# A change to a kernel

A Trainium2 kernel in raw Bass. Each change is traced through the code before it is run; then its result is given, and at the end why.

## The inputs

From the reference program:

~~~python
kernel_name = 'mk_conv_seq_d2_conv_nchw128_6e939a'
~~~

The reference program's inputs, by name, type and shape:

~~~text
x: float32 [4, 128, 64, 64]
L0_conv_ln1_w: float32 [128]
L0_conv_ln1_b: float32 [128]
L0_conv_qkv_w: float32 [384, 128]
L0_conv_proj_w: float32 [128, 128]
L0_conv_proj_b: float32 [128]
L0_conv_ln2_w: float32 [128]
L0_conv_ln2_b: float32 [128]
L0_conv_fc1_w: float32 [256, 128]
L0_conv_fc1_b: float32 [256]
L0_conv_fc2_w: float32 [128, 256]
L0_conv_fc2_b: float32 [128]
L1_conv_conv_w: float32 [128, 128, 3, 3]
L1_conv_conv_b: float32 [128]
L1_conv_gn_w: float32 [128]
L1_conv_gn_b: float32 [128]
L1_conv_in_proj_w: float32 [64, 16]
L1_conv_conv1d_w: float32 [32, 1, 4]
L1_conv_conv1d_b: float32 [32]
L1_conv_x_proj_w: float32 [33, 32]
L1_conv_dt_proj_w: float32 [32, 1]
L1_conv_dt_proj_b: float32 [32]
L1_conv_A_log: float32 [32, 16]
L1_conv_D: float32 [32]
L1_conv_out_proj_w: float32 [16, 32]
~~~

## The kernel

This version passes the check below. Parts that the changes do not touch are left out, as marked.

~~~python
from contextlib import ExitStack
import numpy as np
import concourse.bass as bass
from concourse import mybir
F32 = mybir.dt.float32
F16 = mybir.dt.float16
BF16 = mybir.dt.bfloat16
ALU = mybir.AluOpType
ACT = mybir.ActivationFunctionType
AX = mybir.AxisListType
C = 128
HEADS, HD = 4, 32
SIDE = 64
PAD = SIDE + 2
N = SIDE * SIDE
TC = 512
NCH = N // TC
ROWS = TC // SIDE
NJ = HEADS * NCH
# ... lines 20 to 22 left out
NB = 8
GROUPS_J = 6
# ... lines 25 to 35 left out
def consumed(J, u):
    last = (u + NB) // 3 + 1 if u < NB else GROUPS_J + (u - NB) // 3 + 1
    return J * GROUPS_J + last
START = 1
TWO = 2
L, F, E, ST_N, DCONV = 8, 16, 32, 16, 4
RB = 4
NM = N // TC
SLOTS = 11
# ... lines 45 to 53 stand in the diff
RAW = {"conv1d": 256, "dt_row": 128}
def build(nc, x_in, consts_in, raw_in, out, B):
    at, pos, raw_at, raw_pos = {}, 0, {}, 0
    for k, width in WIDTHS.items():
        at[k] = pos
# ... lines 59 to 62 left out
    with ExitStack() as ctx:
        sb = lambda name, shape, dt=F32: ctx.enter_context(nc.sbuf_tensor(name, shape, dt))
        sems = lambda names: [ctx.enter_context(nc.semaphore("s_" + name)) for name in names.split()]
# ... lines 66 to 73 left out
        def take(shape, dt=F32):
            size = int(np.prod(shape)) // (1 if dt == F32 else 2)
            assert used[0] + size <= ARENA, (used[0] + size, ARENA)
            a = arena[:, used[0]:used[0] + size]
            used[0] += size
            if dt != F32:
                a = a.bitcast(dt)
            if len(shape) == 2:
                a = a.rearrange("p (a b) -> p a b", a=shape[0])
            elif len(shape) == 3:
                a = a.rearrange("p (a b c) -> p a b c", a=shape[0], b=shape[1])
            return a
# ... lines 86 to 90 left out
        acc = take([2, 1024])
        osb, lns, rcp = take([TC]), take([TC]), take([TC])
        onrm = take([TC])[0:96, :]
        mx, cneg = take([TILES]), take([4])
        chi, clo = take([128], F16)[0:4, :], take([128], F16)[0:4, :]
        pcur = take([128])[0:96, :]
        used[0] = at_p
        xc, sq, rstd, z, xln = (take([2, TC]) for _ in range(5))
        lnv = take([TC])
        at_final = used[0]
        used[0] = 0
        xln2, hid = take([N]), take([4, TC])
        used[0] = 0
# ... lines 104 to 111 stand in the diff
        prod, cb = take([2, RB * ST_N]), take([2 * RB])
        gs, gsums = take([8]), take([NM])
        used[0] = 0
        raw = take([raw_pos])
        used[0] = at_final
        fin = take([N])
        xr = x
        ps = ctx.enter_context(nc.psum_tensor("ps", [128, 8, TC], F32))
        w = lambda k: cst[:, at[k]:at[k] + WIDTHS[k]]
        vec = lambda k: cst[:, at["vecs"] + VECS.index(k):at["vecs"] + VECS.index(k) + 1]
        s_cst, s_raw, s_x0, s_x, s_out = sems("cst raw x0 x out")
        s_prep, s_fill = sems("prep fill")
        s_mean, s_xc, s_sq, s_var, s_ln, s_rstd, s_z, s_xln = sems("mean xc sq var ln rstd z xln")
        s_qk, s_q1, s_q2, s_v, s_v1 = sems("qk q1 q2 v v1")
        s_sm, s_red, s_cneg, s_ct, s_chi, s_clo, s_cdma = sems("sm red cneg ct chi clo cdma")
        s_st, s_p32, s_pair, s_acc, s_pv, s_oev = sems("st p32 pair acc pv oev")
# ... lines 128 to 135 stand in the diff
        MEAN, VAR, QK, VB = 0, 1, 2, 6
        ST, SM, OB, TB = 0, 4, 6, 7
        FC1, FC2 = 2, 6
        YB, BB = 4, 5
        BANK = {"conv": 6, "turn": 7, "x0": 6, "x1": 7, "z0": 6, "z1": 7, "d0": 6, "d1": 7, "c": 6, "y0": 7,
                "u0": 6, "u1": 7, "y1": 6, "o": 7}
# ... lines 142 to 144 left out
        def front_read(M, what):
            return TWO + M * len(FRONT) + FRONT.index(what) + 1
        def back_read(M, what):
            return TWO + (M + 2) * len(BACK) + BACK.index(what) + 1
        def slot(t, par):
            return {1: 8, 4: 9, 5: 10}[t] if par and t in (1, 4, 5) else t
# ... lines 151 to 193 left out
        def heads(eng, body):
            body(0, 0, True, True, True)
            for h in range(HEADS):
                lo, hi = max(h * NCH, 1), min((h + 1) * NCH, NJ - 2)
# ... lines 198 to 202 left out
        def _(pe):
            def mean(i, L):
                pe.wait_ge(s_xc, START + L)
                nc.tensor.matmul(ps[:, MEAN, :], w("mean"), x[:, ds(i * TC, TC)],
                                 start=True, stop=True).then_inc(s_mean, 1)
            def var(par, L):
                pe.wait_ge(s_sq, L + 1)
                pe.wait_ge(s_ln, START + L)
                nc.tensor.matmul(ps[:, VAR, :], w("mean"), sq[:, par, :],
                                 start=True, stop=True).then_inc(s_var, 1)
            def project(par, K, which):
                for h in range(HEADS):
                    k = h + (HEADS if which == "wk" else 0)
                    pe.wait_ge(s_q2, K + k + 1)
# ... lines 217 to 223 stand in the diff
            pe.sem_inc(s_sum, 3)
            pe.sem_inc(s_bw, len(BACK))
            pe.sem_inc(s_fc2, TWO - START)
            with pe.Fori(0, B) as b:
                pe.wait_ge(s_x0, (b + 1) * 16)
# ... lines 229 to 231 left out
                def qkv(i, par, more):
# ... lines 233 to 241 left out
                    pe.wait_ge(s_v1, START + b * NCH + i)
                    for t in range(4):
                        mm = nc.tensor.matmul(ps[:, VB, 128 * t:128 * t + 128], xln[:, par, 128 * t:128 * t + 128],
                                              w("wv"), start=True, stop=True)
                    mm.then_inc(s_v, 1)
# ... lines 247 to 252 left out
                def scores(j, u, head):
# ... lines 254 to 257 left out
                    for t in range(2):
                        mm = nc.tensor.matmul(ps[:, ST + 2 * (u % 2) + t, :],
# ... lines 260 to 262 left out
                def pv_round(j, h, r):
# ... lines 264 to 274 left out
                    mm = nc.tensor.matmul(ps[96:128, OB, :], w("ones"), acc[:, g % 2, TC * (r % 2):TC * (r % 2) + TC],
# ... lines 276 to 334 left out
                def fc1(i, par):
                    G = G0 + i
                    pe.wait_ge(s_xln, L2 + i + 1)
                    pe.wait_ge(s_gelu, 2 * G + START)
                    for n in range(2):
                        nc.tensor.matmul(ps[:, FC1 + 2 * par + n, :], w("w1")[:, 128 * n:128 * n + 128],
                                         xln2[:, ds(i * TC, TC)], start=True, stop=True).then_inc(s_fc1, 1)
                fc1(0, 0)
                def mlp(i, par, more):
# ... lines 344 to 346 left out
                    pe.wait_ge(s_gelu, 2 * G + 2 + START + 2)
                    pe.wait_ge(s_x2, START + G)
                    for n in range(2):
                        mm = nc.tensor.matmul(ps[:, FC2, :], w("w2")[:, 128 * n:128 * n + 128],
                                              hid[:, 2 * par + n, :], start=(n == 0), stop=(n == 1))
# ... lines 352 to 367 stand in the diff
                    pe.wait_ge(s_br, back_read(M - 3, "o"))
                    for r in range(RB):
                        mm = nc.tensor.transpose(ps[:, BANK["turn"], 128 * r:128 * r + 128],
                                                 yc[:, 128 * r:128 * r + 128], w("ident"))
                    mm.then_inc(s_fw, 1)
                def xi_half(S, n):
                    pe.wait_ge(s_fr, front_read(M0 + S, "turn"))
                    for t in range(4 * n, 4 * n + 4):
                        for r in range(RB):
                            mm = nc.tensor.matmul(ps[32 * r:32 * r + 32, BANK[f"x{n}"], 128 * (t % 4):128 * (t % 4) + 128],
                                                  w("xi")[:, 32 * t:32 * t + 32], yT[:, 128 * r:128 * r + 128],
                                                  start=True, stop=True)
                    mm.then_inc(s_fw, 1)
                def z_pair(S, n):
                    pe.wait_ge(s_fr, front_read(M0 + S, f"x{n}"))
                    for r in range(2):
                        rows = ps[:, BANK[f"z{n}"], :].rearrange("p (t r e) -> p t r e", t=L, r=2)[:, :, r, :]
                        mm = nc.tensor.matmul(rows, yT[:, 256 * n + 128 * r:256 * n + 128 * r + 128],
                                              w("z").rearrange("p (t e) -> p t e", t=L), start=True, stop=True)
                    mm.then_inc(s_fw, 1)
                def dt_half(S, par, n):
                    pe.wait_ge(s_fr, front_read(M0 + S, f"z{n}"))
                    nc.tensor.matmul(ps[:, BANK[f"d{n}"], :], w("dt"), xcT[:, par, TC * n:TC * n + TC],
                                     start=True, stop=True).then_inc(s_fw, 1)
                def bc_columns(S, par, bank, lo):
                    some = w("bc").rearrange("p (r k) -> p r k", r=RB)[:, :, lo:lo + ST_N]
                    for t in range(L):
                        mm = nc.tensor.matmul(ps[:, bank, 64 * t:64 * t + 64].rearrange("p (r n) -> p r n", r=RB),
                                              xcT[:, par, 128 * t:128 * t + 128], some, start=True, stop=True)
                    return mm
                def c_columns(S, par):
                    pe.wait_ge(s_fr, front_read(M0 + S, "d0"))
                    bc_columns(S, par, BANK["c"], ST_N).then_inc(s_fw, 1)
                def b_columns(S, par):
                    pe.wait_ge(s_dbx, START + (M0 + S) * 14)
                    bc_columns(S, par, BB, 0).then_inc(s_b, 1)
                def turn_u(S, n):
                    M = M0 + S
                    if n == 0:
                        pe.wait_ge(s_u, M + 1)
                        pe.wait_ge(s_fr, front_read(M, "c"))
                    else:
                        pe.wait_ge(s_br, back_read(M - 2, "y0"))
                    for t in range(4):
                        at = TC * n + 128 * t
                        mm = nc.tensor.transpose(ps[:, BANK[f"u{n}"], 128 * t:128 * t + 128], uT[:, at:at + 128], w("ident"))
                    mm.then_inc(s_fw, 1)
                def decay_rates(S, par, t):
                    M = M0 + S
                    if t == 1:
                        pe.wait_ge(s_dt, START + M + 1)
                        pe.wait_ge(s_mul, START + M * 14)
                    else:
                        pe.wait_ge(s_add, M * 12 + 2 * (t - 1))
                    for r in range(RB):
                        mm = nc.tensor.matmul(ps[:, r, :], dtT[32 * r:32 * r + 32, par, 128 * t:128 * t + 128],
                                              negA[32 * r:32 * r + 32, :, :].rearrange("p n e -> p (n e)"),
                                              start=True, stop=True)
                        if r % 2 == 1:
                            mm.then_inc(s_da, 1)
                def direct(S, par, half):
                    M = M0 + S
                    pe.wait_ge(s_gate, 3 + 2 * M + half)
                    if half == 0:
                        pe.wait_ge(s_ucb, START + M + 1)
                    for t in range(4):
                        nc.tensor.matmul(ps[:, YB, 128 * t:128 * t + 128],
                                         xcT[:, par, TC * half + 128 * t:TC * half + 128 * t + 128], w("D"),
                                         start=(t == 0), stop=False)
# ... lines 437 to 446 stand in the diff
                    for n in range(lo, hi):
                        for at, some in runs:
                            k = len(some)
                            of = H[:, at:at + k, :].rearrange("p s (q n e) -> p s q n e", q=RB, n=ST_N)[:, :, :, n, :]
# ... lines 451 to 465 stand in the diff
                    if has_front:
                        pe.wait_ge(s_fr, front_read(M + 2, "u0" if n else "d1"))
                    pe.wait_ge(s_br, back_read(M - 1, "o"))
                    for t in range(4):
                        at = TC * n + 128 * t
                        mm = nc.tensor.transpose(ps[:, BANK[f"y{n}"], 128 * t:128 * t + 128], ymc[:, at:at + 128], w("ident"))
                    mm.then_inc(s_bw, 1)
                def out_project(S, has_front):
                    M = M0 + S
                    pe.wait_ge(s_br, back_read(M, "y1"))
                    if has_front:
                        pe.wait_ge(s_fr, front_read(M + 2, "u1"))
                    rows = ps[:, BANK["o"], :].rearrange("p (r t f) -> p r t f", r=RB, t=L)
                    for t in range(L):
                        mm = nc.tensor.matmul(rows[:, :, t, :], ymT[:, 128 * t:128 * t + 128],
# ... lines 481 to 487 stand in the diff
                for n in range(2):
                    z_pair(0, n)
                for n in range(2):
                    dt_half(0, 0, n)
                c_columns(0, 0)
                b_columns(0, 0)
                for n in range(2):
                    turn_u(0, n)
                decay_rates(0, 0, 1)
                def scan_block(S, par, first, last):
# ... lines 498 to 556 stand in the diff
                nc.tensor.matmul(ps[:, GB, 0:NM], w("group"), gsums[:, :], start=True, stop=True).then_inc(s_gmm, 1)
                pe.wait_ge(s_gsq, b + 1)
                nc.tensor.matmul(ps[:, GB, 0:1], w("group"), gs[:, 2:3], start=True, stop=True).then_inc(s_gvv, 1)
        @block.scalar
        def _(act):
            def square(par, L):
                act.wait_ge(s_xc, START + L + 1)
                nc.scalar.activation(sq[:, par, :], xc[:, par, :], ACT.Square).then_inc(s_sq, 1)
            def inverse_deviation(par, L):
                act.wait_ge(s_var, L + 1)
                nc.scalar.activation(lnv[:, :], ps[:, VAR, :], ACT.Ln, bias=vec("eps")).then_inc(s_ln, 1)
                act.wait_ge(s_ln, START + L + 1)
                nc.scalar.activation(rstd[:, par, :], lnv[:, :], ACT.Exp, scale=-0.5).then_inc(s_rstd, 1)
            act.wait_ge(s_cst, 16)
            for q in (s_ln, s_oev, s_gelu, s_v1):
                act.sem_inc(q, START)
            act.sem_inc(s_gelu, 2)
# ... lines 574 to 580 stand in the diff
                square(0, L0)
                inverse_deviation(0, L0)
                def qkv(i, par, more):
                    L = L0 + i
# ... lines 585 to 634 left out
                def mlp(i, par, more):
                    G = b * NCH + i
                    act.wait_ge(s_fc2, START + G)
                    for n in range(2):
                        act.wait_ge(s_fc1, 2 * G + n + 1)
                        nc.scalar.activation(hid[:, 2 * par + n, :], ps[:, FC1 + 2 * par + n, :], ACT.Gelu,
                                             bias=vec(f"fc1_b{n}")).then_inc(s_gelu, 1)
                chunks(act, mlp)
                M0 = b * NM
                def front(S, what):
                    act.wait_ge(s_fw, (M0 + S) * len(FRONT) + FRONT.index(what) + 1)
                    return ps[:, BANK[what], :]
                def conv_rows(S):
                    act.wait_ge(s_dt, START + M0 + S)
                    nc.scalar.activation(yc[:, :], front(S, "conv"), ACT.Identity, bias=vec("conv_b")).then_inc(s_fr, 1)
                def turned_rows(S):
                    nc.scalar.activation(yT[:, :], front(S, "turn"), ACT.Copy).then_inc(s_fr, 1)
                def silus(S, par):
                    for n in range(2):
                        nc.scalar.activation(xcT[:, par, TC * n:TC * n + TC], front(S, f"x{n}"), ACT.Silu,
                                             bias=vec("conv1d_b")).then_inc(s_fr, 1)
                    if not (isinstance(S, int) and S < 4):
                        act.wait_ge(s_gate, 2 * (M0 + S) - 3)
                    for n in range(2):
                        to = gates_of(S).rearrange("p (t x) -> p t x", t=L)[:, :, 64 * n:64 * n + 64]
# ... lines 660 to 673 stand in the diff
                def c_rows(S, par):
                    act.wait_ge(s_hc, 14 * (M0 + S) + 1)
                    nc.scalar.activation(csb[:, par, :], front(S, "c"), ACT.Copy).then_inc(s_fr, 1)
                def u_rows(S, par):
                    for n in range(2):
                        nc.scalar.activation(us[:, par, TC * n:TC * n + TC], front(S, f"u{n}"), ACT.Copy).then_inc(s_fr, 1)
                def decays(S, t):
                    for pair in range(2):
                        act.wait_ge(s_da, (M0 + S) * 14 + 2 * (t - 1) + pair + 1)
                        nc.scalar.activation(decay(pair), decay(pair), ACT.Exp).then_inc(s_ex, 1)
                def back(S, what):
                    act.wait_ge(s_bw, len(BACK) + (M0 + S) * len(BACK) + BACK.index(what) + 1)
                    return ps[:, BANK[what], :]
                def gated_rows(S, n):
                    nc.scalar.activation(ymT[:, TC * n:TC * n + TC], back(S, f"y{n}"), ACT.Copy).then_inc(s_br, 1)
                def out_rows(S):
                    nc.scalar.activation(xr[:, ds(S * TC, TC)], back(S, "o"), ACT.Copy,
                                         accum_out=gsums[:, ds(S, 1)]).then_inc(s_br, 1)
# ... lines 692 to 698 stand in the diff
                decays(0, 1)
                def scan_block(S, par, first, last):
                    other = 1 - par
                    decays(S, 2)
                    if not last:
                        conv_rows(S + 1)
                    decays(S, 3)
                    if not last:
                        turned_rows(S + 1)
                    decays(S, 4)
                    if not last:
# ... lines 710 to 730 stand in the diff
                gated_rows(NM - 1, 1)
                out_rows(NM - 1)
                nc.scalar.preload_act_table_set("natural_log_exp_and_others")
                act.wait_ge(s_br, back_read(M0 + NM - 1, "o"))
                act.wait_ge(s_gmu, b + 1)
                nc.scalar.activation(fin[:, :], xr[:, :], ACT.Square, bias=gs[:, 1:2],
                                     accum_out=gs[:, 2:3]).then_inc(s_gsq, 1)
                act.wait_ge(s_gvv, b + 1)
                nc.scalar.activation(gs[:, 3:4], ps[:, GB, 0:1], ACT.Ln, bias=vec("eps")).then_inc(s_gln, 1)
# ... lines 740 to 742 left out
                for n in range(4):
                    nc.scalar.activation(fin[:, 1024 * n:1024 * n + 1024], xr[:, 1024 * n:1024 * n + 1024], ACT.Silu,
                                         scale=gs[:, 5:6], bias=gs[:, 6:7]).then_inc(s_gxp, 1)
        @block.vector
        def _(dve):
# ... lines 748 to 754 left out
            dve.sem_inc(s_q2, 4)
            dve.sem_inc(s_red, 2)
            dve.sem_inc(s_tbfree, 1)
            for q in (s_xc, s_on, s_x2, s_mul, s_dbx):
                dve.sem_inc(q, START)
            dve.sem_inc(s_gate, 3)
            dve.wait_ge(s_cst, 16)
            dve.wait_ge(s_raw, 16)
            r = lambda k: raw[:, raw_at[k]:raw_at[k] + RAW[k]]
# ... lines 764 to 773 stand in the diff
                normalise(0, L0)
                def qkv(i, par, more):
                    L = L0 + i
                    K = (b * NCH + i) * 2 * HEADS
                    if more:
                        centre(i + 1, 1 - par, L + 1)
                    for k in range(2 * HEADS):
# ... lines 781 to 785 left out
                        low = st[r:r + 32, ds(i * TC + h * N, TC)]
# ... lines 787 to 866 left out
                M0 = b * NM
                def inputs(S, par, t):
# ... lines 869 to 875 left out
                    for pair in range(2):
                        nc.vector.tensor_tensor(rows_n_e(states(t, par, pair)), over_n(us[:, par, :], t, pair),
                                                over_e(ps[:, BB, :], t, pair), ALU.mult).then_inc(s_dbx, 1)
                def decayed(S, par, t):
                    M = M0 + S
                    for pair in range(2):
                        dve.wait_ge(s_ex, M * 14 + 2 * (t - 1) + pair + 1)
                        if t == 1:
                            dve.wait_ge(s_dbx, START + M * 14 + pair + 1)
                        else:
                            dve.wait_ge(s_add, M * 12 + 2 * (t - 2) + pair + 1)
                        if t == L - 1:
                            dve.wait_ge(s_sum, 3 * M + 3)
                        to = decay(pair) if t < L - 1 else states(t, par, pair)
                        nc.vector.tensor_tensor(to, decay(pair), states(t - 1, par, pair), ALU.mult).then_inc(s_mul, 1)
                def added(S, par, t):
                    M = M0 + S
                    for pair in range(2):
                        dve.wait_ge(s_mul, START + M * 14 + 2 * (t - 1) + pair + 1)
                        dve.wait_ge(s_dbx, START + M * 14 + 2 * t + pair + 1)
                        to = states(t, par, pair)
                        nc.vector.tensor_tensor(to, decay(pair), to, ALU.add).then_inc(s_add, 1)
                def dots(S, par):
                    M = M0 + S
                    dve.wait_ge(s_fr, front_read(M, "c"))
                    nc.vector.tensor_tensor(prod[:, :, :], ends(csb[:, par, :]), ends(ps[:, BB, :]), ALU.mult).then_inc(s_prod, 1)
                    dve.wait_ge(s_prod, M + 1)
# ... lines 903 to 914 stand in the diff
                def scan_block(S, par, first, last):
# ... lines 916 to 928 stand in the diff
                        inputs(S + 1, other, 1)
                        dots(S + 1, other)
                mblocks(dve, scan_block)
                gate(NM - 1, 1, 0)
                gate(NM - 1, 1, 1)
                dve.wait_ge(s_gmm, b + 1)
                nc.vector.tensor_reduce(gs[:, 1:2], ps[:, GB, 0:NM], AX.X, ALU.add, negate=True).then_inc(s_gmu, 1)
                dve.wait_ge(s_grs, b + 1)
                nc.vector.tensor_scalar(gs[:, 5:6], gs[:, 4:5], vec("gn_w"), None, ALU.mult).then_inc(s_gsc2, 1)
                dve.wait_ge(s_gsc2, b + 1)
                nc.vector.scalar_tensor_tensor(out=gs[:, 6:7], in0=gs[:, 1:2], scalar=gs[:, 5:6], in1=vec("gn_b"),
                                               op0=ALU.mult, op1=ALU.add).then_inc(s_gsc, 1)
                for n in range(4):
                    dve.wait_ge(s_gxp, b * 4 + n + 1)
                    rows = fin[:, 1024 * n:1024 * n + 1024].rearrange("p (r w) -> p r w", r=16)
                    nc.vector.tensor_tensor(rows, rows,
                                            x2[:, 16 * n + 1:16 * n + 17, 1:SIDE + 1], ALU.add).then_inc(s_fin, 1)
        @block.gpsimd
        def _(pool):
            def affine(par, L, norm):
                pool.wait_ge(s_z, L + 1)
                pool.sem_inc(s_seen, 1)
                nc.gpsimd.tensor_scalar(xln[:, par, :], z[:, par, :], vec(f"ln{norm}_w"), vec(f"ln{norm}_b"),
                                        ALU.mult, ALU.add).then_inc(s_xln, 1)
            pool.wait_ge(s_cst, 16)
            pool.sem_inc(s_dt, START)
            pool.sem_inc(s_ucb, START)
# ... lines 956 to 959 left out
            with pool.Fori(0, B) as b:
# ... lines 961 to 967 left out
                def weights(j, J):
                    pool.wait_ge(s_proj, START + J)
                    pool.sem_inc(s_seen, 1)
                    nc.gpsimd.tensor_copy(pcur[:, :], w("proj")[0:96, ds((j & (NJ - NCH)) * (128 // NCH), 128)]).then_inc(s_pcur, 1)
                def attend(j, first, has_next, has_max):
# ... lines 973 to 975 left out
                    for g in range(GROUPS_J - 1):
# ... lines 977 to 979 left out
                        pool.sem_inc(s_seen, 1)
                        nc.gpsimd.tensor_tensor(acc[:, g % 2, :], p32[:, u % NB, :], p32[:, (u + 1) % NB, :],
                                                ALU.add).then_inc(s_pair, 1)
                        pool.wait_ge(s_p32, J * UNITS + u + 3)
                        pool.wait_ge(s_pair, J * (GROUPS_J - 1) + g + 1)
                        nc.gpsimd.tensor_tensor(acc[:, g % 2, :], acc[:, g % 2, :], p32[:, (u + 2) % NB, :],
                                                ALU.add).then_inc(s_acc, 1)
                    pool.wait_ge(s_p32, (J + 1) * UNITS)
                    pool.wait_ge(s_pv, J * GROUPS_J + GROUPS_J + 4)
                    pool.sem_inc(s_seen, 1)
                    nc.gpsimd.tensor_tensor(acc[:, 1, 0:TC], p32[:, (UNITS - 1) % NB, 0:TC],
                                            p32[:, (UNITS - 1) % NB, TC:2 * TC], ALU.add).then_inc(s_acc, 1)
# ... lines 992 to 1010 stand in the diff
                    pool.wait_ge(s_cb, M0 + S + 1)
                    pool.wait_ge(s_fr, front_read(M0 + S, "u1"))
                    nc.gpsimd.tensor_tensor(ucb[:, par, :].rearrange("p (t r e) -> p t r e", t=2, r=RB),
                                            ends(us[:, par, :]).rearrange("p t (r e) -> p t r e", r=RB),
                                            cb[:, :].rearrange("p (t r) -> p t r", t=2).unsqueeze(3).broadcast_to([128, 2, RB, E]),
                                            ALU.mult).then_inc(s_ucb, 1)
                def times_c(S, par, t, pair):
# ... lines 1018 to 1034 stand in the diff
                ones_of_k()
        @block.sync
        def _(sp):
            sp.dma_start(cst[:, :], consts_in).then_inc(s_cst, 16)
            sp.dma_start(raw[:, :], raw_in).then_inc(s_raw, 16)
            sp.sem_inc(s_out, START)
# ... lines 1041 to 1047 left out
            def send_rows(j, J):
                sp.wait_ge(s_clo, J + 1)
                sp.sem_inc(s_step, 1)
# ... lines 1051 to 1071 left out
def layout(inp):
# ... lines 1073 to 1089 left out
    vec = {k: L0(k) for k in ("ln1_w", "ln1_b", "ln2_w", "ln2_b", "fc2_b")}
    vec["fc1_b0"], vec["fc1_b1"] = L0("fc1_b")[:128], L0("fc1_b")[128:]
    vec["eps"] = np.full(128, EPS, np.float32)
    M = lambda k: g["L1_conv_" + k]
# ... lines 1094 to 1104 left out
    dt_col, dt_row, bc, o_w = (np.zeros((4, E, 4, n), np.float32) for n in (E, E, 2 * ST_N, F))
# ... lines 1106 to 1110 left out
    parts["dt"], parts["bc"], parts["out"] = dt_col.reshape(128, 128), bc.reshape(128, 128), o_w.reshape(128, 64)
    row = np.arange(128)
    parts["D"] = np.diag(np.tile(M("D"), 4))
    n_group = C // GROUPS * N
    parts["group"] = np.where(row[:, None] // 32 == row // 32, np.float32(1.0 / n_group), np.float32(0))
# ... lines 1116 to 1122 stand in the diff
    return join(parts, WIDTHS), join(raws, RAW)
def kernel(**inputs):
    import concourse.bacc as bacc
    from concourse.bass_utils import run_bass_kernel_spmd
    nc = bacc.Bacc("TRN2", target_bir_lowering=False, num_devices=1)
    x = np.ascontiguousarray(inputs["x"])
# ... lines 1129 to 1136 left out
~~~

## The check

Each version is built for the chip and then run in the instruction-level simulator with its race detector on. The run must end, and the outputs must be finite and agree with the reference within bounds. A version can fail by a data race, a semaphore race, a deadlock, NaN or inf, wrong values, a read of memory that it has not written, or a refusal by the build. The simulator fills memory that was never written with NaN and refuses most reads of bytes that still belong to an earlier tile.

## Change 1, to the kernel above

~~~diff
--- before.py
+++ after.py
@@ -45,9 +45,10 @@
 FRONT = ("conv", "turn", "x0", "x1", "z0", "z1", "d0", "d1", "c", "u0", "u1")
 BACK = ("y0", "y1", "o")
 STEPS = range(1, L)
+FOLDED = ST_N // 2
 GROUPS = 4
 VECS = ["ln1_w", "ln1_b", "ln2_w", "ln2_b", "fc1_b0", "fc1_b1", "fc2_b", "eps",
-        "conv_b", "gn_w", "gn_b", "conv1d_b", "dt_b"]
+        "conv_b", "gn_w", "gn_b", "conv1d_b", "dt_b", "dt_over"]
 WIDTHS = {"mean": 128, "ident": 128, "ones": 32, "wq": 384, "wk": 384, "wv": 128, "proj": 512, "spread": 128, "head_bias": 4,
           "w1": 256, "w2": 256, "vecs": len(VECS), "conv": 9 * 128, "xi": 256, "z": 256, "dt": 128, "bc": 128,
           "out": 64, "D": 128, "group": 128, "A": ST_N, "mask": E}
@@ -104,8 +105,8 @@
         H = take([SLOTS, RB * ST_N * E])
         xcT, us, dtT = (take([2, L * 128]) for _ in range(3))
         sz = take([4, L * 128])
-        vdt, mdt = take([L * 128]), take([L * 128])
-        uT, yc, yT = vdt, mdt[:, 0:TC], mdt[:, TC:2 * TC]
+        over, mdt = take([L * 128]), take([L * 128])
+        uT, yc, yT = over, mdt[:, 0:TC], mdt[:, TC:2 * TC]
         csb = take([2, L * RB * ST_N])
         ucb = take([2, 2 * 128])
         ymc, ymT = take([L * 128]), take([L * 128])
@@ -128,8 +129,8 @@
         s_lns, s_rcp, s_bc, s_on, s_pcur, s_proj, s_tbfree = sems("lns rcp bc on pcur proj tbfree")
         s_fc1, s_gelu, s_fc2, s_x2 = sems("fc1 gelu fc2 x2")
         s_fw, s_fr, s_bw, s_br = sems("fw fr bw br")
-        s_m, s_over, s_e, s_l, s_dt, s_u, s_b = sems("m over e l dt u b")
-        s_da, s_ex, s_mul, s_add, s_dbx, s_hc, s_sum = sems("da ex mul add dbx hc sum")
+        s_m, s_e, s_l, s_dt, s_u, s_b = sems("m e l dt u b")
+        s_da, s_ex, s_mul, s_add, s_dbx, s_hc, s_fold, s_sum = sems("da ex mul add dbx hc fold sum")
         s_prod, s_cb, s_ucb, s_gate = sems("prod cb ucb gate")
         s_gmm, s_gmu, s_gsq, s_gvv, s_gln, s_grs, s_gsc2, s_gsc, s_gxp, s_fin = sems("gmm gmu gsq gvv gln grs gsc2 gsc gxp fin")
         s_seen, s_step = sems("seen step")
@@ -217,7 +218,7 @@
                     nc.tensor.matmul(ps[0:96, QK + h, :], w(which)[:, 96 * h:96 * h + 96], xln[:, par, :],
                                      start=True, stop=True).then_inc(s_qk, 1)
             pe.wait_ge(s_cst, 16)
-            pe.wait_ge(s_prep, 5)
+            pe.wait_ge(s_prep, 6)
             pe.sem_inc(s_pv, GROUPS_J)
             for q in (s_proj, s_fc2):
                 pe.sem_inc(q, START)
@@ -352,16 +353,18 @@
                     mm.then_inc(s_fc2, 1)
                 chunks(pe, mlp)
                 M0 = b * NM
-                def conv(S):
-                    M = M0 + S
-                    pe.wait_ge(s_fr, M * len(FRONT) + 1)
-                    pe.wait_ge(s_br, back_read(M - 3, "y1"))
-                    for n in range(9):
+                def conv(S, lo, hi):
+                    M = M0 + S
+                    if lo == 0:
+                        pe.wait_ge(s_fr, M * len(FRONT) + 1)
+                        pe.wait_ge(s_br, back_read(M - 3, "y1"))
+                    for n in range(lo, hi):
                         rows = x2[:, ds(8 * S + n // 3, 8), n % 3:n % 3 + SIDE]
                         mm = nc.tensor.matmul(ps[:, BANK["conv"], :].rearrange("p (r w) -> p r w", r=8),
                                               w("conv")[:, 128 * n:128 * n + 128], rows,
                                               start=(n == 0), stop=(n == 8))
-                    mm.then_inc(s_fw, 1)
+                    if hi == 9:
+                        mm.then_inc(s_fw, 1)
                 def turn(S):
                     M = M0 + S
                     pe.wait_ge(s_fr, front_read(M, "conv"))
@@ -437,10 +440,10 @@
                     at = 384 if half else 0
                     nc.tensor.matmul(ps[:, YB, at:at + 128], w("ident"), ucb[:, par, 128 * half:128 * half + 128],
                                      start=False, stop=False)
-                def sum_states(S, ts, ranks, par, lo, hi):
+                def sum_states(S, ts, par, lo, hi):
                     M = M0 + S
                     if lo == 0:
-                        pe.wait_ge(s_hc, 15 + 14 * M + (14 if 7 in ts else 6))
+                        pe.wait_ge(s_fold, 7 * M + (7 if 7 in ts else 3))
                     runs = [(slot(ts[0], par), ts)]
                     if len(ts) == 4 and par:
                         runs = [(slot(4, par), ts[:2]), (slot(6, par), ts[2:])]
@@ -451,15 +454,15 @@
                             to = ps[:, YB, 128 * (some[0] % 4):128 * (some[0] % 4) + 128 * k]
                             mm = nc.tensor.matmul(to.rearrange("p (s q e) -> p s q e", s=k, q=RB), w("ident"), of,
                                                   start=False,
-                                                  stop=(n == ST_N - 1 and ts != (2, 3) and some is runs[-1][1]))
-                    if hi == ST_N:
+                                                  stop=(n == FOLDED - 1 and ts != (2, 3) and some is runs[-1][1]))
+                    if hi == FOLDED:
                         mm.then_inc(s_sum, 1)
                 def sum_23(S, par, lo, hi):
-                    sum_states(S, (2, 3), None, par, lo, hi)
+                    sum_states(S, (2, 3), par, lo, hi)
                 def sum_1(S, par):
-                    sum_states(S, (1,), None, par, 0, ST_N)
+                    sum_states(S, (1,), par, 0, FOLDED)
                 def sum_4567(S, par, lo, hi):
-                    sum_states(S, (4, 5, 6, 7), None, par, lo, hi)
+                    sum_states(S, (4, 5, 6, 7), par, lo, hi)
                 def turn_y(S, n, has_front):
                     M = M0 + S
                     pe.wait_ge(s_gate, 3 + 2 * M + n + 1)
@@ -481,7 +484,7 @@
                                               w("out").rearrange("p (r f) -> p r f", r=RB), start=True, stop=True)
                     mm.then_inc(s_bw, 1)
                 pe.wait_ge(s_x2, START + (b + 1) * NCH)
-                conv(0)
+                conv(0, 0, 9)
                 turn(0)
                 for n in range(2):
                     xi_half(0, n)
@@ -498,59 +501,52 @@
                     other = 1 - par
                     decay_rates(S, par, 2)
                     if not last:
-                        conv(S + 1)
+                        conv(S + 1, 0, 6)
                     decay_rates(S, par, 3)
+                    if not last:
+                        conv(S + 1, 6, 9)
                     if not first:
                         direct(S - 1, other, 1)
                     if not last:
                         turn(S + 1)
+                    decay_rates(S, par, 4)
                     if not first:
-                        sum_4567(S - 1, other, 0, 6)
-                    decay_rates(S, par, 4)
-                    if not last:
-                        xi_half(S + 1, 0)
-                        xi_half(S + 1, 1)
+                        sum_4567(S - 1, other, 0, 2)
+                    if not last:
+                        for n in range(2):
+                            xi_half(S + 1, n)
+                        for n in range(2):
+                            z_pair(S + 1, n)
+                    decay_rates(S, par, 5)
+                    if not last:
+                        for n in range(2):
+                            dt_half(S + 1, other, n)
                     if not first:
-                        sum_4567(S - 1, other, 6, 8)
-                    if not last:
-                        z_pair(S + 1, 0)
-                        z_pair(S + 1, 1)
-                    if not first:
-                        sum_4567(S - 1, other, 8, 10)
-                    decay_rates(S, par, 5)
-                    if not first:
-                        sum_4567(S - 1, other, 10, 12)
-                    if not last:
-                        dt_half(S + 1, other, 0)
-                        dt_half(S + 1, other, 1)
-                    if not first:
-                        sum_4567(S - 1, other, 12, 16)
+                        sum_4567(S - 1, other, 2, FOLDED)
                     decay_rates(S, par, 6)
                     if not last:
                         c_columns(S + 1, other)
                     if not first:
                         turn_y(S - 1, 0, not last)
+                    decay_rates(S, par, 7)
+                    if not last:
+                        for n in range(2):
+                            turn_u(S + 1, n)
+                        b_columns(S + 1, other)
                     direct(S, par, 0)
-                    sum_23(S, par, 0, 8)
-                    decay_rates(S, par, 7)
-                    sum_23(S, par, 8, 10)
-                    if not last:
-                        turn_u(S + 1, 0)
-                        turn_u(S + 1, 1)
-                        b_columns(S + 1, other)
+                    sum_23(S, par, 0, 4)
+                    if not last:
+                        decay_rates(S + 1, other, 1)
                     if not first:
                         turn_y(S - 1, 1, not last)
-                    sum_23(S, par, 10, 13)
-                    if not last:
-                        decay_rates(S + 1, other, 1)
+                    sum_23(S, par, 4, FOLDED)
+                    sum_1(S, par)
                     if not first:
                         out_project(S - 1, not last)
-                    sum_23(S, par, 13, 16)
-                    sum_1(S, par)
                 mblocks(pe, scan_block)
                 direct(NM - 1, 1, 1)
                 turn_y(NM - 1, 0, False)
-                sum_4567(NM - 1, 1, 0, ST_N)
+                sum_4567(NM - 1, 1, 0, FOLDED)
                 turn_y(NM - 1, 1, False)
                 out_project(NM - 1, False)
                 pe.wait_ge(s_br, back_read(M0 + NM - 1, "o"))
@@ -574,7 +570,7 @@
             act.sem_inc(s_fr, TWO)
             act.sem_inc(s_br, TWO + 2 * len(BACK))
             nc.scalar.activation(expA[:, :], w("A"), ACT.Exp).then_inc(s_prep, 1)
-            act.wait_ge(s_prep, 5)
+            act.wait_ge(s_prep, 6)
             with act.Fori(0, B) as b:
                 L0 = b * 2 * NCH
                 nc.scalar.preload_act_table_set("natural_log_exp_and_others")
@@ -660,14 +656,13 @@
                         nc.scalar.activation(to, front(S, f"z{n}").rearrange("p (t x) -> p t x", t=L),
                                              ACT.Silu).then_inc(s_fr, 1)
                     nc.scalar.preload_act_table_set("natural_log_exp_and_others")
-                def raw_dt(S):
-                    act.wait_ge(s_dt, START + M0 + S)
+                def dt_over(S):
                     for n in range(2):
-                        nc.scalar.activation(vdt[:, TC * n:TC * n + TC], front(S, f"d{n}"), ACT.Identity,
-                                             bias=vec("dt_b")).then_inc(s_fr, 1)
+                        act.wait_ge(s_m, 2 * (M0 + S) + n + 1)
+                        nc.scalar.activation(over[:, TC * n:TC * n + TC], front(S, f"d{n}"), ACT.Relu,
+                                             bias=vec("dt_over")).then_inc(s_fr, 1)
                 def soft_dt(S):
                     M = M0 + S
-                    act.wait_ge(s_m, M + 1)
                     nc.scalar.activation(mdt[:, :], mdt[:, :], ACT.Exp).then_inc(s_e, 1)
                     act.wait_ge(s_e, M + 1)
                     nc.scalar.activation(mdt[:, :], mdt[:, :], ACT.Ln, bias=1.0).then_inc(s_l, 1)
@@ -692,7 +687,7 @@
                 conv_rows(0)
                 turned_rows(0)
                 silus(0, 0)
-                raw_dt(0)
+                dt_over(0)
                 soft_dt(0)
                 c_rows(0, 0)
                 u_rows(0, 0)
@@ -710,21 +705,20 @@
                         silus(S + 1, other)
                     decays(S, 5)
                     if not last:
-                        raw_dt(S + 1)
+                        dt_over(S + 1)
+                        soft_dt(S + 1)
                     decays(S, 6)
                     if not last:
-                        soft_dt(S + 1)
                         c_rows(S + 1, other)
                     if not first:
                         gated_rows(S - 1, 0)
                     decays(S, 7)
                     if not last:
                         u_rows(S + 1, other)
+                    if not last:
+                        decays(S + 1, 1)
                     if not first:
                         gated_rows(S - 1, 1)
-                    if not last:
-                        decays(S + 1, 1)
-                    if not first:
                         out_rows(S - 1)
                 mblocks(act, scan_block)
                 gated_rows(NM - 1, 0)
@@ -764,10 +758,11 @@
             nc.vector.memset(x2[:, :, :], 0.0).then_inc(s_prep, 1)
             nc.vector.tensor_tensor(w("xi"), w("xi"), r("conv1d"), ALU.mult).then_inc(s_prep, 1)
             nc.vector.tensor_tensor(w("dt"), w("dt"), r("dt_row"), ALU.mult).then_inc(s_prep, 1)
-            dve.wait_ge(s_prep, 4)
+            nc.vector.tensor_scalar(vec("dt_over"), vec("dt_b"), -30.0, None, ALU.add).then_inc(s_prep, 1)
+            dve.wait_ge(s_prep, 5)
             nc.vector.tensor_tensor(negA[:, :, :], expA[:, :].unsqueeze(2).broadcast_to([128, ST_N, E]),
                                     w("mask").unsqueeze(1).broadcast_to([128, ST_N, E]), ALU.mult).then_inc(s_prep, 1)
-            dve.wait_ge(s_prep, 5)
+            dve.wait_ge(s_prep, 6)
             with dve.Fori(0, B) as b:
                 L0 = b * 2 * NCH
                 centre(0, 0, L0)
@@ -903,12 +898,18 @@
                     dve.wait_ge(s_ucb, START + M)
                     nc.vector.tensor_reduce(cb[:, :], prod[:, :, :].rearrange("p t (r n) -> p (t r) n", n=ST_N), AX.X,
                                             ALU.add).then_inc(s_cb, 1)
+                def bounded_dt(S):
+                    for n in range(2):
+                        dve.wait_ge(s_fw, (M0 + S) * len(FRONT) + FRONT.index(f"d{n}") + 1)
+                        nc.vector.tensor_scalar(mdt[:, TC * n:TC * n + TC], ps[:, BANK[f"d{n}"], :], vec("dt_b"), 30.0,
+                                                ALU.add, ALU.min).then_inc(s_m, 1)
                 def gate(S, par, n):
                     M = M0 + S
                     dve.wait_ge(s_sum, 3 * M + 5 + n)
                     dve.wait_ge(s_bw, len(BACK) * M + n + 1)
                     nc.vector.tensor_tensor(ymc[:, TC * n:TC * n + TC], ps[:, YB, :], gates_of(S)[:, TC * n:TC * n + TC],
                                             ALU.mult).then_inc(s_gate, 1)
+                bounded_dt(0)
                 inputs(0, 0, 0)
                 inputs(0, 0, 1)
                 dots(0, 0)
@@ -916,13 +917,15 @@
                     other = 1 - par
                     for t in STEPS:
                         decayed(S, par, t)
+                        if t == 5 and not last:
+                            bounded_dt(S + 1)
                         if t < L - 1:
                             added(S, par, t)
                         if t < L - 2:
                             inputs(S, par, t + 1)
                         if t == 1 and not first:
                             gate(S - 1, other, 0)
-                        if t == 4 and not first:
+                        if t == 5 and not first:
                             gate(S - 1, other, 1)
                     if not last:
                         inputs(S + 1, other, 0)
@@ -992,19 +995,11 @@
                 qchunks(pool, attend)
                 weights(NJ - 1, b * NJ + NJ - 1)
                 M0 = b * NM
-                def soft_dt(S):
-                    M = M0 + S
+                def dt_u(S, par):
+                    M = M0 + S
+                    pool.wait_ge(s_l, M + 1)
                     pool.wait_ge(s_fr, front_read(M, "d1"))
-                    pool.sem_inc(s_seen, 1)
-                    nc.gpsimd.tensor_scalar(mdt[:, :], vdt[:, :], 30.0, None, ALU.min).then_inc(s_m, 1)
-                    pool.wait_ge(s_m, M + 1)
-                    pool.sem_inc(s_seen, 1)
-                    nc.gpsimd.tensor_scalar(vdt[:, :], vdt[:, :], -30.0, 0.0, ALU.add, ALU.max).then_inc(s_over, 1)
-                def dt_u(S, par):
-                    M = M0 + S
-                    pool.wait_ge(s_over, M + 1)
-                    pool.wait_ge(s_l, M + 1)
-                    nc.gpsimd.tensor_tensor(dtT[:, par, :], vdt[:, :], mdt[:, :], ALU.add).then_inc(s_dt, 1)
+                    nc.gpsimd.tensor_tensor(dtT[:, par, :], over[:, :], mdt[:, :], ALU.add).then_inc(s_dt, 1)
                     pool.wait_ge(s_dt, START + M + 1)
                     nc.gpsimd.tensor_tensor(uT[:, :], dtT[:, par, :], xcT[:, par, :], ALU.mult).then_inc(s_u, 1)
                 def direct(S, par):
@@ -1018,17 +1013,19 @@
                     pool.wait_ge(s_mul, START + (M0 + S) * 14 + 2 * min(t, L - 2) + pair + 1)
                     of = rows_n_e(states(t, par, pair))
                     nc.gpsimd.tensor_tensor(of, of, over_e(csb[:, par, :], t, pair), ALU.mult).then_inc(s_hc, 1)
-                soft_dt(0)
+                def fold(S, par, t):
+                    pool.wait_ge(s_hc, 15 + (M0 + S) * 14 + 2 * t)
+                    half = H[:, slot(t, par), :].rearrange("p (q k x) -> p q k x", q=RB, k=2)
+                    nc.gpsimd.tensor_tensor(half[:, :, 0, :], half[:, :, 0, :], half[:, :, 1, :], ALU.add).then_inc(s_fold, 1)
                 dt_u(0, 0)
                 def scan_block(S, par, first, last):
                     direct(S, par)
                     for t in STEPS:
-                        if t == 4 and not last:
-                            soft_dt(S + 1)
                         times_c(S, par, t, 0)
+                        times_c(S, par, t, 1)
                         if t == 4 and not last:
                             dt_u(S + 1, 1 - par)
-                        times_c(S, par, t, 1)
+                        fold(S, par, t)
                 mblocks(pool, scan_block)
                 pool.wait_ge(s_sum, 3 + (M0 + NM) * 3)
                 pool.sem_inc(s_seen, 1)
@@ -1116,7 +1113,7 @@
     parts["A"] = np.tile(M("A_log"), (4, 1))
     parts["mask"] = np.where(row[:, None] % E == np.arange(E), np.float32(-1), np.float32(0))
     vec.update(conv_b=M("conv_b"), gn_w=M("gn_w"), gn_b=M("gn_b"), conv1d_b=np.tile(M("conv1d_b"), 4),
-               dt_b=np.tile(M("dt_proj_b"), 4))
+               dt_b=np.tile(M("dt_proj_b"), 4), dt_over=np.tile(M("dt_proj_b"), 4))
     parts["vecs"] = np.stack([vec[k] for k in VECS], 1)
     raws = {"conv1d": taps.reshape(128, 256), "dt_row": dt_row.reshape(128, 128)}
     join = lambda d, keys: np.ascontiguousarray(np.concatenate([np.asarray(d[k], np.float32) for k in keys], 1))
~~~

### Trace

**Step 1. Hunks in order.**
- Constants: `FOLDED` = 8, and a `dt_over` column in `VECS` (cst grows 4 bytes per partition).
- Arena: `vdt` is renamed `over`, same size; `uT = over`; yc/yT stay in `mdt`.
- Semaphores: `s_over` goes, `s_fold` comes.
- PE: `s_prep` wait becomes 6; `conv` split 0..6 and 6..9; `sum_states` waits on `s_fold` and runs n < 8; scan block reordered.
- ACT: `s_prep` 6; `dt_over` (Relu) replaces `raw_dt`, dropping its `s_dt` wait; soft_dt loses its `s_m` wait; scan reordered.
- DVE: computes `vec("dt_over")`; new `bounded_dt`; `gate(S-1,1)` moves from t=4 to t=5.
- Pool: soft_dt goes; `dt_u` waits `s_l` and `s_fr`; `fold` added; `dt_u` moves after both times_c(4).
- Host: `dt_over` initial data.

**Step 2. Does `s_prep` reach 6, and is 5 safe before negA?** ACT gives 1 (expA). DVE gives memset, xi, dt and dt_over, so 5 exist before `dve.wait_ge(s_prep, 5)`. negA makes 6. Relu sees dt_b−30 because ACT waits for 6. Other starting waits may lie in left-out lines.

**Step 3. Arithmetic of dt.** `bounded_dt` gives min(d+dt_b, 30); `dt_over` gives max(d+dt_b−30, 0). Softplus of the first plus the second is the old value. DVE reads PSUM fp32 as its single tensor input with a [P,1] and an immediate scalar, which is legal. Relu sits in every activation set.

**Step 4. Is `mdt` free when DVE writes it?** It holds yc and yT. `bounded_dt` waits `s_fw` at d0. On PE, z_pair(S+1,0), z_pair(S+1,1), then dt_half(0) are issued in that order, and the Trainium skill's TensorE page says matmuls complete in program order. So every yT read is over, and the earlier turn of yc too. The next yc write is `conv_rows`, with `act.wait_ge(s_dt, START + M0 + S)`: the previous dt_u has read mdt. That closes both directions.

**Step 5. Is `over` free without the dropped `s_dt` wait?** Its last readers are turn_u(S-1) on PE and the last writer is Pool's uT product. turn_u waits `s_u`, M+1, so Pool has written it and has read `over` before that. dt_half of the next block follows turn_u on PE, and `front(S,"d0")` waits for dt_half. The removed wait is covered. Pool then reads `over` after `front_read(M, "d1")`, after both Relus, and mdt after `s_l`.

**Step 6. `s_m` and banks 6/7.** Two increments per block: M=0 gives waits 1 and 2, M=1 gives 3 and 4, M=7 gives 15 and 16. ACT reads bank d{n} only after DVE's read. The next PE write of bank 6 (c) waits `front_read(d0)`; bank 7 (y0, from the second scan block on) waits `front_read(d1)`. Both imply that DVE's read ended. Exp needs both mdt halves: dt_over's n=1 wait already covers them.

**Step 7. Split conv.** conv(S+1,0,6) opens bank 6 with `start` at n=0; decay_rates(3) writes banks 0..3; conv(6,9) ends it and increments `s_fw` once. Nothing else enters bank 6 between. The wait M*11+1 equals front_read(M-1,"u0") = 2+11(M-1)+10. Correct.

**Step 8. Fold counts.** `c_rows` asks 14M+1 and the old sum asked 15+14M+14 for the last product, so 15 is the base. fold(t) waits 15+14M+2t, after times_c(t,1). For t=1, M=0: 17, both pairs. `s_fold` is 7 per block; sum_23 and sum_1 ask 7M+3 (t=1..3), sum_4567 asks 7M+7. Only in-order Pool increments meet them.

**Step 9. Fold layout.** A slot has 4·16·32 = 2048 elements; `(q k x)` with k=2 gives x=256 = 8·32, so n and n+8 of one q are added. PE reads n=0..7 from `(q n e)`. The sum is complete. DVE's decayed(t+1) has read states(t) because times_c waits `s_mul` at 2·min(t,6)+pair+1; t=7 waits 13/14, its own products. The in-place output equals in0 exactly.

**Step 10. Slot reuse.** PE's sum follows `s_fold`, so `s_sum` also covers Pool's reads of the upper half. Slot 7: `dve.wait_ge(s_sum, 3 * M + 3)` before decayed(7). Slot 6 is written by inputs(S,6) at t=5, now before gate(S-1,1); formerly that gate at t=4 had awaited s_sum 3(M-1)+6 = 3M+3. Does inputs have its own wait? Its waiting lines 869 to 875 are left out, so this stays unproved. decayed(7) states the same 3M+3 explicitly although the old gate preceded it, so printed code does not lean on the gate there.

**Step 11. Cycle through gates.** DVE at t=5 of block S: bounded_dt waits PE dt_half, which follows decay_rates(5) (s_add 12M+8, added(4)) and z reads by silus after decays(4). No DVE work after t=4 is needed. An s_sum wait for 3M+3 is met by sum_4567(S-1,2,8), issued before decay_rates(6), needing folds of S-1 only. direct(S-1,1) waits gate(S-1,0), done at t=1. direct(S,0) waits 3+2M, gate(S-1,1), at t=5.

**Step 12. Pool against the rest.** At t=4 Pool does times_c(4,0), times_c(4,1) (s_mul of decayed(5)), then dt_u(S+1), waiting `s_l`: ACT after decays(5), DVE after decayed(5). Folds 1..3 already exist for sum_23. turn_u waits `s_u` after decay_rates(7), and back_read y0 is given by ACT's gated_rows(S-1,0) before decays(7). u_rows precedes gated_rows(S-1,1), while PE issues turn_u before turn_y(1). decays(S+1,1) precedes it too, matching PE. out_rows is last on both.

**Step 13. PE/YB and BB.** b_columns waits START+14(M+1), all seven inputs of S; DVE gives them by t=5. sum_1 in block S runs after sum_23, making 3M+5, which gate(S,0) awaits at t=1 of the next block. The tail direct, turn_y, sum, turn_y keeps the old order. First block: bounded_dt(0) waits s_fw d0, and PE's prologue needs no DVE result after x2; no cycle.

**Step 14. dtT and xcT.** dt_u(S+1) writes dtT[other], last read by decay_rates(S-1,7), earlier on PE than the d matmul. silus overwrites xcT[other] after x0, which PE issues after direct(S-1,other,1).

**Step 15. Weighing.** No printed line gives a fault. The riskiest new access is DVE's write to `mdt`, closed by the `s_fw` wait at d{n}; the residual risk is slot 6 in inputs, whose waits are unprinted. The forecast is a pass.

Verdict before the run: it passes the check (chance of passing: 80 in 100).

### Result

The version passed the check. It also gave the right result on a Trainium2 chip.

## Why change 1 passed

A near version failed with a data race:

~~~text
PsumBankConflict: PSUM bank conflict (core 0): Activation READ(ps) and the earlier DVE READ(ps) both use PSUM bank 6, partitions 0-31, and nothing orders them: the earlier instruction is DVE instruction #1301 and engine Activation is only synchronized with DVE instructions through #1300.
[cut]
~~~

From that version to this one (the hunks that bear on the fault; 4 others are left out):

~~~diff
--- before.py
+++ after.py
@@ -401,5 +401,4 @@
                 def c_columns(S, par):
                     pe.wait_ge(s_fr, front_read(M0 + S, "d0"))
-                    pe.wait_ge(s_m, 2 * (M0 + S) + 1)
                     bc_columns(S, par, BANK["c"], ST_N).then_inc(s_fw, 1)
                 def b_columns(S, par):
@@ -470,6 +469,4 @@
                     if has_front:
                         pe.wait_ge(s_fr, front_read(M + 2, "u0" if n else "d1"))
-                        if n == 0:
-                            pe.wait_ge(s_m, 2 * (M + 2) + 2)
                     pe.wait_ge(s_br, back_read(M - 1, "o"))
                     for t in range(4):
@@ -662,9 +659,9 @@
                 def dt_over(S):
                     for n in range(2):
+                        act.wait_ge(s_m, 2 * (M0 + S) + n + 1)
                         nc.scalar.activation(over[:, TC * n:TC * n + TC], front(S, f"d{n}"), ACT.Relu,
                                              bias=vec("dt_over")).then_inc(s_fr, 1)
                 def soft_dt(S):
                     M = M0 + S
-                    act.wait_ge(s_m, 2 * M + 2)
                     nc.scalar.activation(mdt[:, :], mdt[:, :], ACT.Exp).then_inc(s_e, 1)
                     act.wait_ge(s_e, M + 1)
~~~

The most fragile place is the bank that two engines now read. `bounded_dt` on DVE and `dt_over` on Activation both read `BANK["d0"]` (6) and `BANK["d1"]` (7), and both start from the same `s_fw` count. The line that holds them apart is `act.wait_ge(s_m, 2 * (M0 + S) + n + 1)`, before each Relu. `s_m` rises once per DVE read, so the waits are 1 and 2 for block 0, and 15 and 16 for block 7.

The near version had no such wait in `dt_over`. It put `act.wait_ge(s_m, 2 * M + 2)` in `soft_dt`, after both Relus, and guarded PE's next writes in `c_columns` and `turn_y`. That protected the bytes of `mdt` and the banks against PE, but not read against read. The message names Activation READ and DVE READ in bank 6, partitions 0-31; likely these are the d0 Relu and the first `tensor_scalar` of `bounded_dt`.

The rule comes from the message and the Trainium skill's PSUM page: two engines may not use one bank and quadrant together, two reads included. With the new wait the PE guards become redundant, since `front_read` of d0 or d1 now implies that DVE's read ended. The skill reports wrong read data for such collisions on trn2; the near version on a chip: not run.

The trace in hindsight. The forecast was right. Step 6 decided it: "ACT reads bank d{n} only after DVE's read", with waits 1 and 2, 3 and 4, 15 and 16, which recount correctly. It also shows that PE's `front_read` waits for d0 and d1 cover DVE's read. One statement in step 13 is false as written: "PE's prologue needs no DVE result after x2". `c_columns(0, 0)` waits `front_read(M0 + S, "d0")`, and that Relu now waits for `s_m` from `bounded_dt(0)`. Its conclusion of no cycle still holds, because `bounded_dt(0)` needs only the d matmuls, which PE issues before that wait. Step 15 ranks DVE's write to `mdt` as the riskiest access; the near run shows that the shared bank was the sharper risk, though step 6 had closed it. Step 10 rested on the left-out lines of `inputs`: the pass found no race on slot 6 there, yet does not show which wait orders it. Step 2 left further start-up waits open for the same reason; the run ended, so none blocked it. The separate chip run gave the right result.

To carry over. When a change gives a PSUM bank a second reading engine, check that a semaphore orders the two reads themselves, bank by bank. Waits that guard only the next PSUM write or the SBUF result leave the two reads free to collide.
